# A change to a kernel

A Trainium2 kernel in Tile. Each change is traced through the code before it is run; then its result is given, and at the end why.

## The reference

~~~python
import numpy as np
import jax
import jax.numpy as jnp
def _softmax(x, axis=-1):
    return jax.nn.softmax(x, axis=axis)
def _gelu(x):
    return jax.nn.gelu(x, approximate=True)
def _silu(x):
    return jax.nn.silu(x)
def _sigmoid(x):
    return jax.nn.sigmoid(x)
def _layernorm(x, axis=-1, eps=1e-05):
    m = jnp.mean(x, axis=axis, keepdims=True)
    v = jnp.var(x, axis=axis, keepdims=True)
    return (x - m) / jnp.sqrt(v + eps)
def _scatter_add(tgt, idx, src, axis=0):
    return tgt.at[idx].add(src)
def _segment_sum(src, seg, n):
    return jax.ops.segment_sum(src, seg, n)
kernel_name = 'mk_recurrent_d1_jaxref_r4_6f8e87'
def setup_inputs(seed: int=0):
    np.random.seed(seed)
    _w = jnp.asarray
    def _L0_attn_setup():
        import jax, jax.numpy as jnp
        import numpy as np
        B, N, H = (1, 1024, 512)
        NH, HD = (16, H // 16)
        WINDOW = 1024
        EPS = 1e-06
        THETA = 10000.0
        NEG = -1e+30
        def rmsnorm(x, w):
            var = jnp.mean(jnp.square(x.astype(jnp.float32)), axis=-1, keepdims=True)
            return (x * jax.lax.rsqrt(var + EPS)).astype(w.dtype) * w
        def rotate_half(x):
            x1, x2 = (x[..., :x.shape[-1] // 2], x[..., x.shape[-1] // 2:])
            return jnp.concatenate((-x2, x1), axis=-1)
        key = jax.random.key(seed)
        k1, k2, k3 = jax.random.split(key, 3)
        x = jax.random.normal(k1, (B, N, H), dtype=jnp.float32)
        w_qkv = jax.random.normal(k2, (H, 3 * H), dtype=jnp.float32) * (1.0 / np.sqrt(H))
        w_out = jax.random.normal(k3, (H, H), dtype=jnp.float32) * (1.0 / np.sqrt(H))
        q_gamma = jnp.ones((HD,), dtype=jnp.float32)
        k_gamma = jnp.ones((HD,), dtype=jnp.float32)
        return {'x': x, 'w_qkv': w_qkv, 'w_out': w_out, 'q_gamma': q_gamma, 'k_gamma': k_gamma}
    _L0_attn_in = _L0_attn_setup()
    def _L0_ffn_setup():
        import jax, jax.numpy as jnp
        import numpy as np
        DIM = 512
        HID = 1408
        ZERO_POINT = 128.0
        def _qlinear(x, wq, scale):
            W = (wq.astype(jnp.float32) - ZERO_POINT) * scale[:, None]
            return jnp.einsum('bsd,hd->bsh', x, W)
        key = jax.random.key(seed)
        ks = jax.random.split(key, 7)
        B, S = (4, 512)
        sg = jax.random.uniform(ks[1], (HID,)) * (0.02 / np.sqrt(DIM)) + 0.0001
        su = jax.random.uniform(ks[3], (HID,)) * (0.02 / np.sqrt(DIM)) + 0.0001
        sd = jax.random.uniform(ks[5], (DIM,)) * (0.02 / np.sqrt(HID)) + 0.0001
        return {'x': jax.random.normal(ks[0], (B, S, DIM), dtype=jnp.float32), 'wq_gate': jax.random.randint(ks[2], (HID, DIM), 0, 64, dtype=jnp.int32), 's_gate': sg, 'wq_up': jax.random.randint(ks[4], (HID, DIM), 0, 64, dtype=jnp.int32), 's_up': su, 'wq_down': jax.random.randint(ks[6], (DIM, HID), 0, 64, dtype=jnp.int32), 's_down': sd}
    _L0_ffn_in = _L0_ffn_setup()
    _d = {'L0_attn_x': _L0_attn_in['x'], 'L0_attn_w_qkv': _L0_attn_in['w_qkv'], 'L0_attn_w_out': _L0_attn_in['w_out'], 'L0_attn_q_gamma': _L0_attn_in['q_gamma'], 'L0_attn_k_gamma': _L0_attn_in['k_gamma'], 'L0_ffn_wq_gate': _L0_ffn_in['wq_gate'], 'L0_ffn_s_gate': _L0_ffn_in['s_gate'], 'L0_ffn_wq_up': _L0_ffn_in['wq_up'], 'L0_ffn_s_up': _L0_ffn_in['s_up'], 'L0_ffn_wq_down': _L0_ffn_in['wq_down'], 'L0_ffn_s_down': _L0_ffn_in['s_down']}
    _x0 = _d['L0_attn_x']
    _d['L0_attn_x'] = jax.random.normal(jax.random.fold_in(jax.random.key(seed), 1), (4, 512, 512), dtype=_x0.dtype)
    del _x0
    return _d
def reference(L0_attn_x, L0_attn_w_qkv, L0_attn_w_out, L0_attn_q_gamma, L0_attn_k_gamma, L0_ffn_wq_gate, L0_ffn_s_gate, L0_ffn_wq_up, L0_ffn_s_up, L0_ffn_wq_down, L0_ffn_s_down):
    def _L0_attn_ref(x, w_qkv, w_out, q_gamma, k_gamma):
        import jax, jax.numpy as jnp
        import numpy as np
        B, N, H = (1, 1024, 512)
        NH, HD = (16, H // 16)
        WINDOW = 1024
        EPS = 1e-06
        THETA = 10000.0
        NEG = -1e+30
        def rmsnorm(x, w):
            var = jnp.mean(jnp.square(x.astype(jnp.float32)), axis=-1, keepdims=True)
            return (x * jax.lax.rsqrt(var + EPS)).astype(w.dtype) * w
        def rotate_half(x):
            x1, x2 = (x[..., :x.shape[-1] // 2], x[..., x.shape[-1] // 2:])
            return jnp.concatenate((-x2, x1), axis=-1)
        b, n, _ = x.shape
        qkv = jnp.einsum('bnh,hm->bnm', x, w_qkv)
        q, k, v = jnp.split(qkv, 3, axis=-1)
        q = q.reshape(b, n, NH, HD).transpose(0, 2, 1, 3)
        k = k.reshape(b, n, NH, HD).transpose(0, 2, 1, 3)
        v = v.reshape(b, n, NH, HD).transpose(0, 2, 1, 3)
        q = rmsnorm(q, q_gamma)
        k = rmsnorm(k, k_gamma)
        inv_freq = 1.0 / THETA ** (jnp.arange(0, HD, 2, dtype=jnp.float32) / HD)
        t = jnp.arange(n, dtype=jnp.float32)
        freqs = t[:, None] * inv_freq[None, :]
        emb = jnp.concatenate((freqs, freqs), axis=-1)
        cos = jnp.cos(emb)[None, None, :, :]
        sin = jnp.sin(emb)[None, None, :, :]
        q = q * cos + rotate_half(q) * sin
        k = k * cos + rotate_half(k) * sin
        kv_len = k.shape[-2]
        q_idx = jnp.arange(n)[:, None] + (kv_len - n)
        k_idx = jnp.arange(kv_len)[None, :]
        mask = (q_idx >= k_idx) & (q_idx - k_idx <= WINDOW)
        scores = jnp.einsum('bhqd,bhkd->bhqk', q, k) / np.sqrt(HD)
        scores = jnp.where(mask[None, None, :, :], scores, NEG)
        attn = jax.nn.softmax(scores, axis=-1)
        out = jnp.einsum('bhqk,bhkd->bhqd', attn, v)
        out = out.transpose(0, 2, 1, 3).reshape(b, n, H)
        return jnp.einsum('bnh,hm->bnm', out, w_out)
    def _L0_ffn_ref(x, wq_gate, s_gate, wq_up, s_up, wq_down, s_down):
        import jax, jax.numpy as jnp
        import numpy as np
        DIM = 512
        HID = 1408
        ZERO_POINT = 128.0
        def _qlinear(x, wq, scale):
            W = (wq.astype(jnp.float32) - ZERO_POINT) * scale[:, None]
            return jnp.einsum('bsd,hd->bsh', x, W)
        gate = _qlinear(x, wq_gate, s_gate)
        gate = jax.nn.silu(gate)
        up = _qlinear(x, wq_up, s_up)
        return _qlinear(gate * up, wq_down, s_down)
    x = L0_attn_x
    xn = _layernorm(x, axis=-1)
    s = _L0_attn_ref(xn, L0_attn_w_qkv, L0_attn_w_out, L0_attn_q_gamma, L0_attn_k_gamma)
    g = _silu(_L0_ffn_ref(xn, L0_ffn_wq_gate, L0_ffn_s_gate, L0_ffn_wq_up, L0_ffn_s_up, L0_ffn_wq_down, L0_ffn_s_down))
    x = x + s * g
    return x
_drawn_inputs = setup_inputs
def setup_inputs(seed=0):
    import zlib
    import numpy as np
    out = dict(_drawn_inputs(seed))
    spreads = {'L0_attn_q_gamma': (1.0, 0.6), 'L0_attn_k_gamma': (1.0, 0.6)}
    factors = {'L0_attn_w_qkv': 8.0,
     'L0_attn_w_out': 8.0,
     'L0_ffn_s_gate': 8.0,
     'L0_ffn_s_up': 8.0,
     'L0_ffn_s_down': 8.0}
    for name, (base, spread) in spreads.items():
        noise = np.random.default_rng([zlib.crc32(name.encode()), seed]).standard_normal(out[name].shape)
        drawn = base * np.exp(spread * noise) if base else spread * noise
        out[name] = jnp.asarray(drawn.astype(out[name].dtype))
    for name, factor in factors.items():
        out[name] = (out[name] * factor).astype(out[name].dtype)
    return out
~~~

## The kernel

This version passes the check below. Parts that the changes do not touch are left out, as marked.

~~~python
from contextlib import ExitStack
import numpy as np
import concourse.bass as bass
import concourse.tile as tile
from concourse import mybir
from concourse.bass import ts
from concourse.masks import make_identity
from concourse._compat import with_exitstack
F32 = mybir.dt.float32
F32R = mybir.dt.float32r
BF16 = mybir.dt.bfloat16
U32 = mybir.dt.uint32
# ... lines 13 to 18 left out
B, N, D = 4, 512, 512
NH, HD = 16, 32
HID = 1408
NT = N // P
# ... lines 23 to 58 left out
):
# ... lines 60 to 78 left out
    def bank_a(name):
        return ps_a.tile([P, 512], F32, tag="a", name=name)
    def bank_t(name):
        return ps_t.tile([P, 512], F32, tag="t", name=name)
# ... lines 83 to 151 left out
    def prepare_scales(srow, at):
        tp = bank_t("sps")
# ... lines 154 to 157 left out
            nc.vector.tensor_copy(gam[:, :, 1, lo : lo + half], gam[:, :, 0, hi : hi + half])
        tab_f = tab.rearrange("p t a c d -> p t (a c d)")
        gam_f = gam.rearrange("p a c d -> p (a c d)")
        nc.vector.tensor_tensor(
            tab_f, tab_f, gam_f.unsqueeze(1).to_broadcast([P, NT, 4 * HD]), ALU.mult
        )
    def preparations():
        down = 0
        for fs in chunks:
            for f in fs:
                for name, src, dst in (("g", wq_gate, wgT), ("u", wq_up, wuT)):
                    yield src[ts(f, P), :], NC, dst[:, :, ts(f, P)], f"{name}_{f}"
            while down <= fs[-1]:
                n = min(4, NF - down)
                for m in range(NC):
                    yield (
                        wq_down[ts(m, P), down * P : (down + n) * P],
                        n,
                        wdT[:, down : down + n, ts(m, P)],
                        f"d_{m}_{down}",
                    )
                down += n
    todo = list(preparations())
    n_prep = len(todo)
    largest = const.tile([P, n_prep], F32, name="largest")
    loaded, cast, finished = [], [], set()
    rooms = [piece(i) for i in range(NC)]
    rooms += [wout[:, i, :] for i in range(NC)] + [oT[:, g, :] for g in range(1, NC)]
    now = [0]
    def load_weights(n):
        for _ in range(n):
            if todo and rooms:
                src, k, dst, name = todo.pop(0)
                room = rooms.pop(0)
                raw = room[:, : k * P]
                nc.sync.dma_start(raw.bitcast(U32), src.bitcast(U32))
                loaded.append((now[0], room, raw, k, dst, name))
    def cast_weights():
        _, room, raw, k, dst, name = loaded.pop(0)
# ... lines 197 to 204 stand in the diff
                nc.tensor.transpose(bank[:, ts(i * 4 + c, P)], narrow[:, ts(c, P)], ident16)
        for i, (_, room, _, k, dst, name) in enumerate(blocks):
            at = len(finished)
            nc.vector.tensor_scalar(
                dst,
                bank[:, i * 4 * P : (i * 4 + k) * P].rearrange("p (c r) -> p c r", r=P),
                -ZERO_POINT,
                None,
                ALU.add,
                ALU.max,
                accum_out=largest[:, at : at + 1],
            )
# ... lines 217 to 227 stand in the diff
                cast_weights()
    def find_wide():
        assert len(finished) == n_prep
        row = small.tile([P, 1], F32, tag="row", name="largest_row")
        nc.vector.tensor_reduce(row, largest, AX.X, ALU.max)
        yield
        tp = bank_t("largest_t")
        nc.tensor.transpose(tp[0:1, 0:P], row, ident)
        nc.vector.tensor_reduce(row[0:1, :], tp[0:1, 0:P], AX.X, ALU.max)
        nc.vector.tensor_single_scalar(wide, row[0:1, :], EXACT_MAX, ALU.is_ge)
        yield
    units = [(b, g) for b in range(B) for g in range(NC)]
    qT = seq.tile([P, N], F32, name="qT")
    kT = seq.tile([P, N], F32, name="kT")
    xnT = seq.tile([P, NC, N], F32, name="xnT")
    xh = seq.tile([P, NC, N], F32R, name="xh")
    xl = seq.tile([P, NC, N], F32R, name="xl")
    acc = seq.tile([P, NT, D], F32, name="acc")
    h = seq.tile([P, FC, 2, N], F32R, name="h")
    minus_half = const.tile([P, 2 * HPG], F32, name="minus_half")
    nc.gpsimd.memset(minus_half, -0.5)
    def inverse_root(dst, a, eps):
        nc.gpsimd.tensor_scalar_add(dst, a, eps)
        nc.gpsimd.tensor_tensor(dst, dst, minus_half[:, : dst.shape[-1]], ALU.pow)
    class Norm:
        def __init__(self, b):
            self.b = b
            self.mv = small.tile([P, NT, 2], F32, tag="mv", name=f"mv_{b}")
            self.rstd = small.tile([P, NT], F32, tag="ln_rstd", name=f"ln_rstd_{b}")
        def stats(self, t):
            st = small.tile([P, nc.vector.BN_STATS_DIM], F32, tag="st", name=f"st_{self.b}_{t}")
            nc.vector.bn_stats(st, x_tiles[self.b, t])
            nc.vector.bn_aggr(self.mv[:, t, :], st)
        def roots(self, ts_):
            inverse_root(self.rstd[:, ts_], self.mv[:, ts_, 1], LN_EPS)
        def apply(self, t):
            xt = x_tiles[self.b, t]
            nc.vector.tensor_scalar(
                xt, xt, self.mv[:, t, 0:1], self.rstd[:, t : t + 1], ALU.subtract, ALU.mult
            )
        def turn(self, t):
            tp = bank_t(f"xnt_{self.b}_{t}")
            for c in range(NC):
                nc.tensor.transpose(tp[:, ts(c, P)], x_tiles[self.b, t][:, ts(c, P)], ident)
            nc.scalar.copy(xnT[:, :, ts(t, P)], tp.rearrange("p (c r) -> p c r", r=P))
        def cut(self, t, engine=nc.gpsimd):
            cols = ts(t, P)
            nc.scalar.copy(xh[:, :, cols], xnT[:, :, cols])
            engine.tensor_tensor(
                xl[:, :, cols], xnT[:, :, cols], xh[:, :, cols].bitcast(F32), ALU.subtract
            )
    squares = seq.tile([P, 2 * P], F32, name="squares")
    class Projection:
# ... lines 281 to 284 left out
        def product(self, t, other=False):
            bank = (bank_t if other else bank_a)(f"qkv_{self.b}_{self.g}_{t}")[:, : 3 * P]
            for c in range(NC):
                nc.tensor.matmul(
                    bank.rearrange("p (i d) -> p i d", i=3),
                    lhsT=xnT[:, c, ts(t, P)],
                    rhs=wqkv[:, c, :, self.g, :],
                    start=(c == 0),
                    stop=(c == NC - 1),
                )
            self.banks[t] = bank
        def square(self, t):
            nc.scalar.activation(squares, self.banks[t][:, : 2 * P], AF.Square)
        def keep(self, t):
            nc.scalar.copy(self.v[:, t, :], self.banks[t][:, 2 * P :])
        def rotate(self, t, squared=False, adder=nc.gpsimd):
            bank = self.banks[t]
            name = f"{self.b}_{self.g}_{t}"
            if not squared:
                self.square(t)
                self.keep(t)
            qk = qp.tile([P, 2 * P], F32, tag="qk", name=f"qk_{name}")
            qs = tp_.tile([P, 2 * P], F32, tag="qs", name=f"qs_{name}")
            def four(a):
                return a.rearrange("p (i h d) -> p i h d", i=2, d=HD)
            def table(k, cols):
                a = tab[:, t, :, k, cols]
                return a.unsqueeze(2).to_broadcast([P, 2, HPG, a.shape[-1]])
            bank4 = four(bank[:, : 2 * P])
            nc.vector.tensor_tensor(four(qk), bank4, table(0, slice(0, HD)), ALU.mult)
            for lo, hi in ((0, half), (half, 0)):
                lo, hi = slice(lo, lo + half), slice(hi, hi + half)
                nc.vector.tensor_tensor(
                    four(qs)[:, :, :, lo], bank4[:, :, :, hi], table(1, lo), ALU.mult
                )
            ss = small.tile([P, 2 * HPG], F32, tag="ss", name=f"ss_{name}")
            nc.vector.tensor_reduce(ss, heads(squares), AX.X, ALU.add)
            adder.tensor_tensor(qk, qk, qs, ALU.add)
            inverse_root(ss, ss, HD * RMS_EPS)
            nc.gpsimd.tensor_tensor(
                heads(qk), heads(qk), ss.unsqueeze(2).to_broadcast([P, 2 * HPG, HD]), ALU.mult
            )
            self.qk[t] = qk
        def turn(self):
            for i, dst in enumerate((qT, kT)):
                tp = bank_t(f"qkt{i}_{self.b}_{self.g}")
                for t in range(NT):
# ... lines 332 to 338 stand in the diff
            self.keys = (t + 1) * P
            self.id = f"{b}_{g}_{t}"
            self.per = min(HPG, N // self.keys)
            self.pieces, self.probs, self.turned = [], [], []
            self.before = None
            self.placed = swapped(b, g)
            self.first = self.way = None
            if self.placed or (t < 2 and (b, g) == units[-1]):
                self.first, self.way = (0, 1, 3, 7)[t], (6, 6, 8, 3)[t]
        def scores(self, banks=None, at=0):
            self.banks = []
            self.whole = banks or [bank_a(f"sc_{self.id}_{j}") for j in range(HPG)]
            for j in range(HPG):
                bank = self.whole[j][:, at : at + self.keys]
                rows = slice(j * HD, (j + 1) * HD)
                nc.tensor.matmul(
                    bank,
                    lhsT=qT[rows, ts(self.t, P)],
                    rhs=kT[rows, : self.keys],
                    start=True,
                    stop=True,
                )
                self.banks.append(bank)
            self.least = small.tile([P, HPG], F32, tag="least", name=f"least_{self.id}")
        def probabilities(self, *js):
            for j in js:
                if self.first is not None:
                    pr = piece(self.first, self.t + 1)[:, j * self.keys : (j + 1) * self.keys]
                else:
                    i = j % self.per
                    if i == 0:
                        self.pieces.append(next_piece("pr"))
                    pr = self.pieces[-1][:, i * self.keys : (i + 1) * self.keys]
                least = self.least[:, j : j + 1]
                nc.vector.tensor_tensor_reduce(
                    out=pr,
                    in0=self.banks[j],
                    in1=mask[:, N - self.keys :],
                    scale=float(HD),
                    scalar=3.0e38,
                    op0=ALU.add,
                    op1=ALU.min,
                    accum_out=least,
                )
                nc.scalar.activation(
                    pr,
                    pr,
                    AF.Exp,
                    bias=least,
                    scale=-1.0,
                    accum_out=self.sums[:, j, self.t : self.t + 1],
                )
                self.probs.append(pr)
        def turn(self, n, scalar):
            tp = bank_t(f"pt_{self.id}_{n}")
            pT = next_piece("pT")
            for i in range(self.per):
                for k in range(self.t + 1):
                    nc.tensor.transpose(
                        tp[:, ts(i * (self.t + 1) + k, P)],
                        self.probs[n * self.per + i][:, ts(k, P)],
                        ident,
                    )
            used = self.per * self.keys
            copy(scalar, pT[:, :used], tp[:, :used])
            self.turned += [
                pT[:, i * self.keys : (i + 1) * self.keys].rearrange("p (k q) -> p k q", q=P)
                for i in range(self.per)
            ]
        def blocks(self, *js):
            n = self.t + 1
            used = HPG * self.keys
# ... lines 411 to 415 left out
        def spread(self):
            used, n = HPG * self.keys, self.t + 1
# ... lines 418 to 425 left out
        def values(self):
            for k in range(self.t + 1):
                for j in range(HPG):
                    nc.tensor.matmul(
                        self.pv[j * HD : (j + 1) * HD, ts(self.t, P)],
                        lhsT=self.v[:, k, ts(j, HD)],
                        rhs=self.turned[j][:, k],
                        start=(k == 0),
                        stop=(k == self.t),
                    )
        def spread_sums(self, tiles=range(NT)):
            n, cols = len(tiles), slice(tiles[0] * P, (tiles[-1] + 1) * P)
            if tiles[0] == 0:
                self.sums_spread, self.rT = work(f"spread_{self.id}"), work(f"rT_{self.id}")
            sums = self.sums[:, :HPG, tiles[0] : tiles[0] + n]
# ... lines 441 to 459 left out
        def turn_sums(self, tiles=range(NT)):
            cols = slice(tiles[0] * P, (tiles[-1] + 1) * P)
            tp = bank_t(f"rt_{self.id}_{tiles[0]}")
            for t in tiles:
                nc.tensor.transpose(tp[:, ts(t, P)], self.sums_spread[:, ts(t, P)], ident)
            nc.scalar.copy(self.rT[:, cols], tp[:, cols])
        def divide(self, tiles=range(NT)):
            cols = slice(tiles[0] * P, (tiles[-1] + 1) * P)
            nc.vector.tensor_tensor(
                oT[:, self.g, cols], self.pv[:, cols], self.rT[:, cols], ALU.mult
            )
# ... lines 471 to 477 left out
    def hidden(b, f, i, other=False):
        assert "gu"[i] + f"_{f}" in finished
        bank = (bank_t if other else bank_a)(f"h{i}_{b}_{f}")
        w = (wgT, wuT)[i]
        for a in (xh, xl):
            for c in range(NC):
                nc.tensor.matmul(
# ... lines 485 to 487 left out
                    start=(c == 0 and a is xh),
                    stop=(c == NC - 1 and a is xl),
                )
        return bank
    def gate(b, f, bank):
        sil = work(f"sil_{b}_{f}")
        nc.scalar.activation(sil, bank, AF.Silu, scale=scales[:, f : f + 1])
        return sil
# ... lines 496 to 500 left out
    def contract_two(b, g):
        banks = [ps_d.tile([P, D], F32, tag="dn", name=f"dn_{b}_{g}_0"), bank_t(f"dn_{b}_{g}_1")]
        fs = chunks[g]
        assert all(f"d_{m}_{f - f % 4}" in finished for m in range(NC) for f in fs)
# ... lines 505 to 516 left out
    def contract(b, g, t, other=False):
        name = f"dn_{b}_{g}_{t}"
        bank = bank_t(name) if other else ps_d.tile([P, D], F32, tag="dn", name=name)
        fs = chunks[g]
        assert all(f"d_{m}_{f - f % 4}" in finished for m in range(NC) for f in fs)
        for i, f in enumerate(fs):
            for a in range(2):
                nc.tensor.matmul(
                    bank,
                    lhsT=h[:, i, a, ts(t, P)],
                    rhs=wdT[:, f, :],
                    start=(i == 0 and a == 0),
                    stop=(f == fs[-1] and a == 1),
                )
        return adding(b, g, t, bank)
    def adding(b, g, t, bank):
        def add():
            at = acc[:, t, :]
            if g == 0:
                nc.vector.tensor_copy(at, bank)
            else:
                nc.vector.tensor_tensor(at, bank, at, ALU.add)
            if (b, g) == units[-1]:
                nc.gpsimd.tensor_tensor(at, at, sdown, ALU.mult)
        return add
    class Result:
        def __init__(self, b):
            self.b, self.gates, self.banks, self.x = b, [], {}, {}
        def gate(self, t):
            at = acc[:, t, :]
            if self.b < B - 1:
                nc.vector.tensor_tensor(at, at, sdown, ALU.mult)
            o = xp.tile([P, D], F32, tag="x", name=f"o_{self.b}_{t}")
            nc.scalar.activation(o, at, AF.Silu)
            self.gates.append(o)
        def load(self, t):
            self.x[t] = xnT[:, t, :] if self.b == B - 1 else work(f"xr_{self.b}_{t}")
            nc.sync.dma_start(self.x[t], xf[ts(self.b * NT + t, P), :])
        def project(self, t, groups=range(NC)):
            if groups[0] == 0:
                self.banks[t] = bank_a(f"so_{self.b}_{t}")
            for g in groups:
                nc.tensor.matmul(
                    self.banks[t],
                    lhsT=oT[:, g, ts(t, P)],
                    rhs=wout[:, g, :],
                    start=(g == 0),
                    stop=(g == NC - 1),
                )
        def finish(self, t, cut=False):
            o = self.gates[t]
            for cols in (slice(0, D // 2), slice(D // 2, D)) if cut else (slice(0, D),):
                a = o[:, cols]
                nc.vector.tensor_tensor(a, self.banks[t][:, cols], a, ALU.mult)
                engine = nc.vector if cut else nc.gpsimd
                engine.tensor_tensor(a, a, self.x[t][:, cols], ALU.add)
        def store(self, t, cut=False):
            o = self.gates[t]
            for i, cols in enumerate((slice(0, D // 2), slice(D // 2, D)) if cut else (slice(0, D),)):
# ... lines 576 to 596 stand in the diff
            lambda: turned(3),
        ]
        for i, f in enumerate(chunks[g]):
            bank = hidden(b, f, 0, other=placed and i == 0)
            sil = gate(b, f, bank)
            if placed and i == 0:
                last.blocks(0, 1, 2)
# ... lines 604 to 610 stand in the diff
            if placed and i == 0:
                last.blocks(3)
                last.spread()
# ... lines 614 to 620 stand in the diff
            if last is None and f == chunks[g][-1]:
# ... lines 622 to 687 stand in the diff
                s[t].blocks(0, 1, 2, 3)
                s[t].spread()
        def beside(t):
            if result is not None:
                result.project(t)
                result.finish(t)
        def load(*tiles):
            if result is not None:
                for t in tiles:
                    result.load(t)
        def values():
            for t in range(NT - 1):
                s[t].values()
        if norm is not None:
            for t in range(NT):
                norm.cut(t)
        load(0)
# ... lines 705 to 734 stand in the diff
            blocks(2)
            fresh.product(0)
            fresh.rotate(0)
            blocks(1)
            if b == 0:
                weights(1)
        load(1, 2)
        for t in range(NT):
# ... lines 743 to 762 stand in the diff
        s[0].scores()
        s[1].scores(s[0].whole, s[0].keys)
        s[0].probabilities(0, 1, 2, 3)
        adds = contract_two(b, g)
        s[1].probabilities(0, 1, 2, 3)
        adds[0]()
        last.values()
        s[2].scores()
        adds[1]()
        s[2].probabilities(0, 1)
        add = contract(b, g, 2)
        last.divide()
        s[0].turn(0, scalar=True)
        s[2].probabilities(2)
        s[1].turn(0, scalar=True)
        s[2].probabilities(3)
        s[1].turn(1, scalar=False)
        add()
        s[0].values()
        s[1].values()
        s[3].scores()
        s[3].probabilities(0, 1)
        add = contract(b, g, 3)
        s[2].turn(0, scalar=False)
        s[3].probabilities(2)
        s[2].turn(1, scalar=False)
        s[3].probabilities(3)
        add()
        first, fourth = range(NT - 1), range(NT - 1, NT)
        s[3].spread_sums(first)
        s[3].spread_sums(fourth)
        for t in range(NT):
            result.gate(t)
        result.project(0, range(NC - 1))
        s[2].turn(2, scalar=False)
        s[2].turn(3, scalar=False)
        result.project(1, range(NC - 1))
        s[3].turn_sums(first)
        s[2].values()
        s[3].turn(0, scalar=False)
        s[3].divide(first)
        result.project(2, range(NC - 1))
        s[3].turn(1, scalar=False)
        result.project(0, range(NC - 1, NC))
        s[3].turn(2, scalar=True)
        result.finish(0)
        result.store(0)
        result.project(1, range(NC - 1, NC))
        s[3].turn_sums(fourth)
        s[3].turn(3, scalar=False)
        result.finish(1)
        result.store(1)
        result.project(2, range(NC - 1, NC))
        result.finish(2)
        result.store(2)
        s[3].values()
        s[3].divide(fourth)
        result.project(3, range(NC - 1))
        result.project(3, range(NC - 1, NC))
        result.finish(3, cut=True)
        result.store(3, cut=True)
    def prologue():
        norm, fresh = Norm(0), Projection(0, 0)
# ... lines 826 to 828 left out
        for t in range(NT):
            norm.stats(t)
            norm.roots(slice(t, t + 1))
            if t:
                norm.apply(t - 1)
                norm.turn(t - 1)
        norm.apply(NT - 1)
        prepare_table()
        norm.cut(0, nc.vector)
        norm.cut(1, nc.vector)
        fresh.product(0)
        fresh.rotate(0)
        norm.turn(NT - 1)
        norm.cut(2, nc.vector)
        norm.cut(3, nc.vector)
# ... lines 844 to 846 left out
        fresh.product(1)
        fresh.rotate(1)
        for _ in range(4):
            cast_weights()
        for t in range(2, NT):
            fresh.product(t)
            fresh.rotate(t)
            turn_weights()
        load_wqkv(slice(1, 2))
        now[0] += 1
        prepare_scales(*scales_in)
        return fresh
    fresh, last, norm, done = prologue(), None, None, None
    for u, (b, g) in enumerate(units):
        result = Result(b - 1) if g == 0 and b else None
        done = result or done
        beside = [[], [], []]
        if g == NC - 2 and b + 1 < B:
            for t in range(NT):
                load_x(b + 1, t)
            norm = Norm(b + 1)
            beside[1] += [lambda t=t: norm.stats(t) for t in (0, 1, 2)]
            beside[2].append(lambda: norm.stats(3))
            beside[2].append(lambda: norm.roots(slice(0, NT)))
        if g == NC - 1 and b + 1 < B:
            for i, tiles in enumerate(((0, 1), (2, 3))):
                beside[i] += [lambda t=t: norm.apply(t) for t in tiles]
        due = norm if g == NC - 1 and b + 1 < B else None
        hidden_window(b, g, last, fresh, result, due, beside)
        if g == 1 and b:
            for t in range(NT):
                done.store(t)
        if (b, g) == (0, NC - 1):
            finding = find_wide()
            next(finding)
            nc.sync.dma_start(sdown, s_down.partition_broadcast(P))
            nc.sync.dma_start(wout, w_out.rearrange("(c p) m -> p c m", p=P))
        if b == 0 and 2 + g < NC:
            load_wqkv(slice(2 + g, 3 + g))
        if (b, g) == (1, 1):
            next(finding)
        s = steps(b, g, fresh.v)
# ... lines 889 to 898 stand in the diff
        result.load(t)
    last_window(b, g, last, s, result)
@with_exitstack
def in_float32(
    ctx: ExitStack,
    tc: tile.TileContext,
    x: bass.AP,
    w_qkv: bass.AP,
    w_out: bass.AP,
    q_gamma: bass.AP,
    k_gamma: bass.AP,
    wq_gate: bass.AP,
    s_gate: bass.AP,
    wq_up: bass.AP,
    s_up: bass.AP,
    wq_down: bass.AP,
    s_down: bass.AP,
    rope: bass.AP,
    out: bass.AP,
):
    nc = tc.nc
    xf = x.rearrange("b t d -> (b t) d")
    of = out.rearrange("b t d -> (b t) d")
    const = ctx.enter_context(tc.tile_pool(name="const", bufs=1))
    xp = ctx.enter_context(tc.tile_pool(name="xp", bufs=2 * NT))
    xtp = ctx.enter_context(tc.tile_pool(name="xtp", bufs=1))
    seq = ctx.enter_context(tc.tile_pool(name="seq", bufs=4))
    pp = ctx.enter_context(tc.tile_pool(name="pp", bufs=6))
    ptp = ctx.enter_context(tc.tile_pool(name="ptp", bufs=6))
    wk = ctx.enter_context(tc.tile_pool(name="wk", bufs=8))
    small = ctx.enter_context(tc.tile_pool(name="small", bufs=4))
    ps_acc = ctx.enter_context(tc.tile_pool(name="ps_acc", bufs=4, space=PSUM))
    ps_mm = ctx.enter_context(tc.tile_pool(name="ps_mm", bufs=3, space=PSUM))
    ps_pv = ctx.enter_context(tc.tile_pool(name="ps_pv", bufs=1, space=PSUM))
    def work(name, dtype=F32):
        return wk.tile([P, N], dtype, tag="wk", name=name)
    def mm_bank(name):
        return ps_mm.tile([P, 512], F32, tag="mm", name=name)
# ... lines 937 to 945 left out
    def load_x(b):
        tiles = []
        for t in range(NT):
            xt = xp.tile([P, D], F32, tag="x", name=f"x_{b}_{t}")
            nc.sync.dma_start(xt, xf[ts(b * NT + t, P), :])
            tiles.append(xt)
        return tiles
# ... lines 953 to 997 left out
    def prepare(src, scale, n, dst, name):
# ... lines 999 to 1001 left out
        nc.vector.tensor_scalar(
            wf[:, : n * P], raw[:, : n * P], -ZERO_POINT, scale, ALU.add, ALU.mult
        )
        tp = mm_bank(f"wt_{name}")
# ... lines 1006 to 1048 left out
    def project_qkv(b, xnT):
# ... lines 1050 to 1052 left out
        def rotated(t):
# ... lines 1054 to 1067 left out
            for i in range(2):
                sq = work(f"sq_{b}_{t}_{i}")
                nc.scalar.activation(sq, banks[i], AF.Square)
                nc.vector.tensor_reduce(
                    ss[:, i, :], sq.rearrange("p (h d) -> p h d", d=HD), AX.X, ALU.add
                )
            nc.vector.tensor_scalar(ss, ss, 1.0 / HD, RMS_EPS, ALU.mult, ALU.add)
# ... lines 1075 to 1077 left out
            for i in range(2):
# ... lines 1079 to 1100 left out
                nc.gpsimd.tensor_tensor(qc, qc, qs, ALU.add)
                res.append(qc)
            return res
        def turn(t, pair):
            for i, dst in enumerate((qT, kT)):
                tp = mm_bank(f"qkt_{b}_{t}_{i}")
                for g in range(NC):
                    nc.tensor.transpose(tp[:, ts(g, P)], pair[i][:, ts(g, P)], ident)
                evacuate(dst[:, :, ts(t, P)], tp.rearrange("p (g r) -> p g r", r=P))
        before = None
        for t in range(NT):
            pair = rotated(t)
            if before is not None:
                turn(*before)
            before = (t, pair)
        turn(*before)
        return qT, kT, v
    def attention(b, qT, kT, v, between):
        oT = seq.tile([P, NC, N], F32, tag="seq", name=f"oT_{b}")
        sums, pvs = {}, {}
        def scores(g, t):
            if t == 0:
                sums[g] = small.tile([P, NT, HPG], F32, tag="sums", name=f"sums_{b}_{g}")
            keys = (t + 1) * P
            banks = []
            for j in range(HPG):
                bank = acc_bank(f"sc_{b}_{g}_{t}_{j}")
                rows = slice(j * HD, (j + 1) * HD)
                nc.tensor.matmul(
                    bank[:, :keys],
                    lhsT=qT[rows, g, ts(t, P)],
                    rhs=kT[rows, g, :keys],
# ... lines 1133 to 1138 left out
            for j in range(HPG):
                pr = pp.tile([P, N], F32, tag="pr", name=f"pr_{b}_{g}_{t}_{j}")
                nc.vector.tensor_tensor_reduce(
                    out=pr[:, :keys],
                    in0=banks[j][:, :keys],
                    in1=mask[:, N - keys :],
                    scale=1.0,
                    scalar=3.0e38,
                    op0=ALU.add,
# ... lines 1148 to 1150 left out
                nc.scalar.activation(
                    pr[:, :keys],
                    pr[:, :keys],
# ... lines 1154 to 1160 left out
        def values(g, t, probs):
            if t == 0:
                pvs[g] = ps_pv.tile([P, N], F32, tag="pv", name=f"pv_{b}_{g}")
            keys = (t + 1) * P
            turned = []
            for j in range(HPG):
                tp = mm_bank(f"pt_{b}_{g}_{t}_{j}")
                for k in range(t + 1):
                    nc.tensor.transpose(tp[:, ts(k, P)], probs[j][:, ts(k, P)], ident)
                pT = ptp.tile([P, N], F32, tag="pT", name=f"pT_{b}_{g}_{t}_{j}")
                evacuate(pT[:, :keys], tp[:, :keys])
                turned.append(pT)
            for k in range(t + 1):
                for j in range(HPG):
                    head = g * HPG + j
                    nc.tensor.matmul(
                        pvs[g][j * HD : (j + 1) * HD, ts(t, P)],
                        lhsT=v[:, k, ts(head, HD)],
                        rhs=turned[j][:, ts(k, P)],
                        start=(k == 0),
                        stop=(k == t),
                    )
            if t == NT - 1:
                finish(g)
# ... lines 1185 to 1197 left out
        before = None
        for g in range(NC):
            for t in range(NT):
                probs = scores(g, t)
                between()
                if before is not None:
                    values(*before)
                before = (g, t, probs)
        values(*before)
# ... lines 1207 to 1221 left out
    def ffn(b, xnT, s, x_tiles):
# ... lines 1223 to 1240 left out
        def contract(f, h):
            for t in range(NT):
                nc.tensor.matmul(
                    down[t],
                    lhsT=h[:, ts(t, P)],
                    rhs=wdT[:, f, :],
                    start=(f == 0),
                    stop=(f == NF - 1),
                )
        before = None
        for f in range(NF):
            h = hidden(f)
            if before is not None:
                contract(*before)
            before = (f, h)
        contract(*before)
        for t in range(NT):
# ... lines 1258 to 1260 left out
            nc.gpsimd.tensor_tensor(o, o, x_tiles[t], ALU.add)
# ... lines 1262 to 1313 left out
~~~

## The check

Each version is built for the chip and then run in the instruction-level simulator with its race detector on. The run must end, and the outputs must be finite and agree with the reference within bounds. A version can fail by a data race, a semaphore race, a deadlock, NaN or inf, wrong values, a read of memory that it has not written, or a refusal by the build. The simulator fills memory that was never written with NaN and refuses most reads of bytes that still belong to an earlier tile. Tile gives a tile its slot at its first write; tiles of one tag take their slots in the order in which the code first writes them, while other ready work may be reordered; a deadlock over slots is found when the kernel is built. The race detector takes semaphore waits and drains, with what follows from them, as order. Queue order serves between TensorE's matmuls and transposes, except in the row-tile case below; on another engine it does not order a compute instruction's write after an earlier compute instruction's read, whatever the distance. It also counts as data races, when nothing orders them, two engines on one PSUM bank and 32-partition quadrant, reads included; two matmuls from different row tiles of one tiling mode into one bank and quadrant; and two Pool instructions in which different Q7 cores both read or both write the same 16 partitions, the cores being counted from each operand's start partition. A wait on an engine's compute instruction covers its earlier compute instructions. Most reads of SBUF or PSUM bytes last written under another tensor's name are refused, padding included.

## Change 1, to the kernel above

~~~diff
--- before.py
+++ after.py
@@ -197,8 +197,8 @@
         narrow = raw.bitcast(BF16)[:, : k * P]
         nc.scalar.copy(narrow, raw.bitcast(U32))
         cast.append((now[0], room, narrow, k, dst, name))
-    def turn_weights(n=2):
-        bank = bank_t(f"wt_{len(finished)}").bitcast(BF16)
+    def turn_weights(n=2, bank=bank_t):
+        bank = bank(f"wt_{len(finished)}").bitcast(BF16)
         blocks = [cast.pop(0) for _ in range(n)]
         for i, (_, room, narrow, k, _, _) in enumerate(blocks):
             for c in range(k):
@@ -217,11 +217,11 @@
             if at >= NC:
                 rooms.append(room)
             finished.add(name)
-    def weights(n=2):
+    def weights(n=2, bank=bank_t):
         now[0] += 1
         ready = [c for c in cast[:n] if now[0] - c[0] >= 1]
         if ready:
-            turn_weights(len(ready))
+            turn_weights(len(ready), bank)
         load_weights(n)
         for _ in range(n):
             if loaded and now[0] - loaded[0][0] >= 2:
@@ -332,7 +332,7 @@
                     nc.tensor.transpose(tp[:, ts(t, P)], self.qk[t][:, ts(i, P)], ident)
                 copy(i == 0, dst, tp)
     def swapped(b, g):
-        return units[0] < (b, g) < units[-1]
+        return (b, g) < units[-1]
     class Step:
         def __init__(self, b, g, t, v, sums, pv):
             self.b, self.g, self.t, self.v, self.sums, self.pv = b, g, t, v, sums, pv
@@ -576,21 +576,15 @@
                 queue = nc.scalar if i else nc.sync
                 queue.dma_start(of[ts(self.b * NT + t, P), cols], o[:, cols])
     def hidden_window(b, g, last, fresh, result, norm, beside):
-        placed = last is not None and last.placed
+        placed = last is not None
         far = placed and g > 0 and (b, g) != units[-1]
-        if result is not None and not placed:
-            result.gate(0)
-        def drain(i):
-            if last is not None and not placed:
-                last.turn(i, scalar=False)
-                last.turn(i + 1, scalar=True)
         def turned(*tiles):
             if norm is not None:
                 for t in tiles:
                     norm.turn(t)
         fills = [
-            lambda: drain(0),
-            lambda: drain(2),
+            lambda: None,
+            lambda: None,
             lambda: (last.send_sums() if far else last.spread_sums(), fresh.turn()) if last is not None else None,
             lambda: turned(0, 1),
             lambda: turned(2),
@@ -604,7 +598,7 @@
             if fills:
                 fills.pop(0)()
             if result is not None:
-                for t in ((), (0, 1))[i] if placed else (2 * i + 1,):
+                for t in ((), (0, 1))[i]:
                     result.gate(t)
             bank = hidden(b, f, 1, other=placed and f == chunks[g][-1])
             gated(sil, f, bank, h[:, i])
@@ -614,7 +608,7 @@
             if fills:
                 fills.pop(0)()
             if result is not None:
-                for t in ((), (2, 3))[i] if placed else ((2,), ())[i]:
+                for t in ((), (2, 3))[i]:
                     result.gate(t)
             for e in beside[i]:
                 e()
@@ -622,66 +616,8 @@
                 fresh.turn()
             if b == 0:
                 weights()
-        if last is not None and not far:
+        if placed and not far:
             last.turn_sums()
-            if not placed:
-                last.values()
-    def attention_window(b, g, last, s, fresh, norm):
-        def halves(*tiles):
-            if norm is not None:
-                for t in tiles:
-                    norm.cut(t)
-        def project(t):
-            fresh.product(t)
-        def rotate(t):
-            fresh.rotate(t)
-        def beside(t):
-            weights()
-        s[0].scores()
-        s[1].scores(s[0].whole, s[0].keys)
-        s[0].probabilities(0, 1, 2, 3)
-        add = contract(b, g, 0)
-        s[1].probabilities(0)
-        add()
-        s[1].probabilities(1, 2, 3)
-        if last is not None:
-            last.divide()
-        add = contract(b, g, 1, other=True)
-        halves(0, 1)
-        s[0].turn(0, scalar=False)
-        project(0)
-        add()
-        rotate(0)
-        beside(0)
-        add = contract(b, g, 2)
-        s[0].values()
-        s[2].scores()
-        add()
-        s[2].probabilities(0, 1, 2, 3)
-        s[1].turn(0, scalar=True)
-        s[1].turn(1, scalar=False)
-        project(1)
-        rotate(1)
-        halves(2, 3)
-        beside(1)
-        add = contract(b, g, 3)
-        s[1].values()
-        s[3].scores()
-        add()
-        s[3].probabilities(0, 1)
-        s[2].turn(0, scalar=True)
-        s[3].probabilities(2)
-        s[2].turn(1, scalar=False)
-        s[3].probabilities(3)
-        project(2)
-        s[2].turn(2, scalar=True)
-        s[2].turn(3, scalar=False)
-        rotate(2)
-        beside(2)
-        project(3)
-        s[2].values()
-        rotate(3)
-        beside(3)
     def placed_window(b, g, last, s, fresh, norm, result):
         def blocks(*ts_):
             for t in ts_:
@@ -705,30 +641,30 @@
         s[0].scores()
         s[1].scores(s[0].whole, s[0].keys)
         s[0].probabilities(0, 1, 2, 3)
-        if g == 0:
+        if result is not None:
             fresh.product(0, other=True)
             fresh.square(0)
         adds = contract_two(b, g)
         s[1].probabilities(0, 1, 2, 3)
         adds[0]()
-        if last.placed:
+        if last is not None:
             last.values()
         s[2].scores()
         adds[1]()
-        if g == 0:
+        if result is not None:
             last.divide()
         elif norm is None:
             blocks(0)
         s[2].probabilities(0, 1, 2, 3)
         add = contract(b, g, 2)
-        if g == 0:
+        if result is not None:
             blocks(0)
             fresh.rotate(0, squared=True)
             fresh.keep(0)
             blocks(2, 1)
             add()
         else:
-            if last.placed:
+            if last is not None:
                 last.receive_sums()
             if norm is not None:
                 blocks(0)
@@ -743,20 +679,21 @@
             if t:
                 fresh.product(t, other=t == NT - 1 or (g > 0 and b > 0 and t == NT - 2))
                 fresh.rotate(t, adder=nc.vector if norm is not None and t == NT - 1 else nc.gpsimd)
-            if t == 1 and g:
+            if t == 1 and result is None:
                 add()
-                last.divide()
+                if last is not None:
+                    last.divide()
             if b == 0 and t:
-                weights(1)
+                weights(2 if g == 0 else 1, bank_a if t == NT - 2 else bank_t)
             beside(t)
             if t == 1:
                 load(3)
-        if g == 0:
+        if result is not None:
             values()
         s[3].scores()
         s[3].probabilities(0, 1, 2, 3)
         contract(b, g, 3)()
-        if g:
+        if result is None:
             values()
     def last_window(b, g, last, s, result):
         turns.update(pr=3, pT=0)
@@ -889,10 +826,7 @@
         if u + 1 == len(units):
             break
         fresh = Projection(*units[u + 1])
-        if swapped(b, g):
-            placed_window(b, g, last, s, fresh, due, result)
-        else:
-            attention_window(b, g, last, s, fresh, due)
+        placed_window(b, g, last, s, fresh, due, result)
         last = s[3]
     result = Result(B - 1)
     for t in range(NT):
~~~

### Trace

1. Hunks in order.
 - `turn_weights` and `weights` gain `bank=bank_t`; PSUM tag "a" or "t".
 - `swapped` now includes (0,0), so its steps get `first`/`way` pieces.
 - `hidden_window`: `placed = last is not None`; `drain`, the early gates and the late `values` go.
 - `attention_window` is deleted.
 - `placed_window`: tests on `g` become tests on `result`; `last` may be None; `weights(2 if g == 0 else 1, bank_a if t == NT - 2 else bank_t)`.
 - The main loop always calls `placed_window`.

2. New argument. `bank = bank(f"wt_{len(finished)}").bitcast(BF16)` rebinds a parameter, which is legal Python. A [128,512] fp32 bank is 1024 bf16 columns; two blocks of four 128-column transposes fill exactly that, in one 2 KiB bank. VectorE reads it at `-ZERO_POINT`, a legal PSUM bf16 read. The name follows `len(finished)`, which rises on each non-empty turn, so names stay distinct.

3. Which units have `result` None? `result = Result(b - 1) if g == 0 and b else None`. For b≥1, `result is not None` equals `g == 0`. Only (0,0) changes branch: it now takes the g>0 path with `norm` None and `last` None.

4. Does every use of `last` survive None at (0,0)? In `hidden_window`, `placed` is False, so `last.blocks`, `last.spread` and `turn_sums` are skipped; the third fill tests `last`; `fresh.turn()` comes from `if last is None and f == chunks[g][-1]`. In `placed_window`, `last.values()`, `receive_sums` and `divide` are each guarded, and the `result` branch with a bare `last.divide()` is not taken. Closed.

5. Chunk shape: gates index `((), (0, 1))[i]` at g=0, so `chunks[0]` has two entries and the others three, which makes 2+3+3+3 = 11 = 1408/128. Blocks: 1-4 g0,u0,g1,u1; 5-8 d_0; 9-14 chunk 1; 15-18 d_4; 19-24 chunk 2; 25-30 chunk 3; 31-34 d_8.

6. Are the weights finished in time, now that (0,0) makes 1+2+2+2 = 7 turns instead of 8? `contract_two(0,0)` asserts blocks 5-8, which the old first `contract(b, g, 0)` asserted at the same point, before any `weights` call of the window. So at least 8 are finished. The prologue's load lines are left out; taking 11 loaded and blocks 9-11 cast after `hidden_window`:
 - now=4: turn 9, cast 12.
 - now=5: turn 10,11, cast 13,14.
 - now=6: turn 12,13, cast 15,16.
 - now=7: turn 14,15, cast 17,18. Finished 15.
 - `hidden_window(0,1)` asserts 10, 12, 14, and turns six: 17, 19, 21. `contract_two(0,1)` needs 18. Holds.
 - Four single turns: 22 to 25.
 - `hidden_window(0,2)` asserts 20, 22, 24; turns reach 27, 29, 31.
 - `placed_window(0,2)`: 32, 33, 34, with a spare call.
 - `hidden_window(0,3)` asserts up to 30, then `find_wide` asserts 34 of 34, and `wout` is loaded after all its rooms are free.

7. Do rooms collide with `oT`? After the first four, seven rooms cycle: wout 0-3, then oT 1, 2, 3. Block 30 is the last in oT 1, 31 in oT 2, 32 in oT 3. `divide` of (0,1) writes `oT[:, 1]` in `placed_window(0,2)` at t==1, when 32 are finished. The older schedule had 33. Block 30 is turned, and no later block lands there (37 > 34). For oT 2 and 3 the writes come a window or more later. The margin shrank by one block but holds.

8. Pieces at (0,0). `rooms = [piece(i) for i in range(NC)]` gives pieces 0-3 to blocks 1-4. The prologue casts these four and turns two at t=2 and two at t=3, and `if at >= NC` never returns those rooms. `probabilities` of s[0] writes piece 0 after the transposes that read it; Tile orders this write after read. Closed.

9. Overlap inside the pieces: t0 in 0 with way 6; t1 in 1-2 with way 6-7; t2 in 3-5 with way 8-10; t3 in 7-10 with way 3-6. At (0,0), `blocks(0)`, `blocks(2)`, `blocks(1)` all precede `s[3].probabilities`, which writes 7-10. `values()` for t 0..2 runs under `if result is None` at the window's end, and the last step's `blocks`, which write 3-6, come in `hidden_window(0,1)`. That is the sequence of the other g>0 windows. The bodies of `blocks` and `spread` are left out, but they depend only on the step.

10. Unit (0,1) now has `far` True: `send_sums` in the fill, `receive_sums` before `divide` at t==1, no `spread_sums`/`turn_sums`. The pairing matches: `placed and not far` is False, and `last is not None` calls the receive. The bodies are left out; the same pair serves (0,2). `last.values()` finishes t=3 columns of the old `pv` before `divide` reads them, and the new `pv` is first written by `values()` at the end, after `divide`. The single slot is free by then.

11. PSUM slots. Could the bank_a turn deadlock? At t=2, `product(2)` takes an "a" bank, `rotate(2)` reads it, then the weight bank is taken, written and read by its own `tensor_scalar`; nothing later is needed for its release. The four banks of `s[3].scores()` follow. At (0,0), `contract_two`'s "t" bank is read by `adds[1]()` before the next "t" bank. `contract(b, g, 2)` is read by `add()` at t==1, before `contract(b, g, 3)` takes the "dn" bank. No cycle.

12. Removed pieces: `next_piece` counters no longer advance at (0,0), but `last_window` resets both with `turns.update(pr=3, pT=0)`. The gates of b≥1 keep order 0,1,2,3, because `last` was already placed there. `acc` at g=0 is still started by `tensor_copy`, since `adding` tests g. Column and row tiles of scores and values are unchanged.

13. Weighing: no printed line gives a certain failure. The riskiest new access is `divide` into `oT[:, 1]` beside weight staging, closed by `finished.add(name)` reaching 32 before t==1. The next is the `send_sums` path at (0,1), closed by the matching `receive_sums`. The residual doubt is the unseen prologue loads and the unseen sums code. The forecast is a pass.

Verdict before the run: it passes the check (chance of passing: 86 in 100).

### Result

The version passed the check. It also gave the right result on a Trainium2 chip.

## Why change 1 passed

A near version produced NaN or inf:

~~~text
NonfiniteError: wt_29_1396 has 109 nan elements, 0.16632080078125%
~~~

From that version to this one:

~~~diff
--- before.py
+++ after.py
@@ -685,5 +685,5 @@
                     last.divide()
             if b == 0 and t:
-                weights(1, bank_a if t == NT - 2 else bank_t)
+                weights(2 if g == 0 else 1, bank_a if t == NT - 2 else bank_t)
             beside(t)
             if t == 1:
~~~

The risk is weight staging that shares `oT` with attention output: `rooms` ends with `oT[:, g, :] for g in range(1, NC)`. By the printed queues, blocks after the fourth cycle through seven rooms, so block 30 (`u_10`) waits in `oT[:, 1]`. `last.divide()` writes `oT[:, self.g, cols]` for (0,1) inside the window of (0,2), at t==1, before that trip's `weights`. Block 30 must be turned by then.

`weights(2 if g == 0 else 1, ...)` ensures it. Unit (0,0) finishes 1+6 = 7 blocks, and the count runs 8, 15, 21, 25, 31, then 32 at the divide.

The near version finishes only 1+3 = 4 there: 8, 12, 18, 22, 28, then 29 at the divide. Its assertions still hold, 18 being exactly enough for `contract_two(0,1)`. The next turn is named from `len(finished)` = 29, hence `wt_29`, and it transposes block 30 after attention output has replaced it. The fp32 output is read as bf16, whose low halves likely form the NaNs. The message's share fits one four-transpose block: 109 of 128 × 512 = 65536 is 0.1663 %. Tile keeps conflicting accesses in program order, so this is no race but a wrong order in the program.

The trace in hindsight. The forecast was right. Steps 6 and 7 decided it: they followed the blocks through the rooms and put 32 finished against block 30 in `oT[:, 1]`. The recount agrees, with 33 in the older schedule. Step 6's start rests on left-out prologue loads and casts; its total of 15 also results if only blocks 9 and 10 are cast when the window opens. Steps 9 and 10 rest on the unprinted bodies of `blocks`, `send_sums` and `receive_sums`, and step 10's "single slot" on an unprinted pool size. The pass settles these doubts for the checker, and the separate chip run gave the right result.

To carry over. When a change alters how many staged blocks are consumed per window, recount which block sits in each borrowed buffer when its owner first writes it; assertions on finished weights do not test that.
